# A change to a kernel

A Trainium2 kernel in raw Bass. Each change is traced through the code before it is run; then its result is given, and at the end why.

## The inputs

From the reference program:

~~~python
kernel_name = 'mk_macaron_d1_jaxref_r8_867f2d'
_drawn_inputs = setup_inputs
def setup_inputs(seed: int=0):
    np.random.seed(seed)
    _w = jnp.asarray
    def _L0_attn_setup():
        import jax, jax.numpy as jnp
        import numpy as np
        B, L, D = (2, 256, 128)
        H, HD = (16, 64)
        LD = 32
        key = jax.random.key(seed)
        ks = jax.random.split(key, 6)
        s = lambda fan_in: 1.0 / np.sqrt(fan_in)
        x_bld = jax.random.normal(ks[0], (B, L, D), dtype=jnp.float32)
        Wq = jax.random.normal(ks[1], (D, H, HD), dtype=jnp.float32) * s(D)
        Wkv_down = jax.random.normal(ks[2], (D, LD), dtype=jnp.float32) * s(D)
        Wk_up = jax.random.normal(ks[3], (LD, H, HD), dtype=jnp.float32) * s(LD)
        Wv_up = jax.random.normal(ks[4], (LD, H, HD), dtype=jnp.float32) * s(LD)
        Wout = jax.random.normal(ks[5], (H, HD, D), dtype=jnp.float32) * s(H * HD)
        return {'x_bld': x_bld, 'Wq': Wq, 'Wkv_down': Wkv_down, 'Wk_up': Wk_up, 'Wv_up': Wv_up, 'Wout': Wout}
    _L0_attn_in = _L0_attn_setup()
    def _L0_ffn_setup():
        import jax, jax.numpy as jnp
        import numpy as np
        INT4_QMAX = 7.0
        def simulate_quantize_int4(w):
            scale = jnp.max(jnp.abs(w)) / INT4_QMAX
            q = jnp.clip(jnp.round(w / scale), -8.0, 7.0)
            return q * scale
        key = jax.random.key(seed)
        k_x, k_w, k_bias, k_a, k_b = jax.random.split(key, 5)
        d_in, features, rank = (128, 128, 16)
        x = jax.random.normal(k_x, (4, 1024, d_in), dtype=jnp.float32)
        kernel = jax.random.normal(k_w, (d_in, features), dtype=jnp.float32)
        bias = jax.random.normal(k_bias, (features,), dtype=jnp.float32)
        a = jax.random.normal(k_a, (d_in, rank), dtype=jnp.float32) * (1.0 / np.sqrt(d_in))
        b = jax.random.normal(k_b, (rank, features), dtype=jnp.float32) * 0.01
        return {'x': x, 'kernel': kernel, 'bias': bias, 'a': a, 'b': b}
    _L0_ffn_in = _L0_ffn_setup()
    _d = {'L0_attn_x_bld': _L0_attn_in['x_bld'], 'L0_attn_Wq': _L0_attn_in['Wq'], 'L0_attn_Wkv_down': _L0_attn_in['Wkv_down'], 'L0_attn_Wk_up': _L0_attn_in['Wk_up'], 'L0_attn_Wv_up': _L0_attn_in['Wv_up'], 'L0_attn_Wout': _L0_attn_in['Wout'], 'L0_ffn_kernel': _L0_ffn_in['kernel'], 'L0_ffn_bias': _L0_ffn_in['bias'], 'L0_ffn_a': _L0_ffn_in['a'], 'L0_ffn_b': _L0_ffn_in['b']}
    _x0 = _d['L0_attn_x_bld']
    _d['L0_attn_x_bld'] = jax.random.normal(jax.random.fold_in(jax.random.key(seed), 1), (16, 512, 128), dtype=_x0.dtype)
    del _x0
    return _d
def setup_inputs(seed=0):
    import zlib
    import numpy as np
    out = dict(_drawn_inputs(seed))
    spreads = {}
    factors = {'L0_ffn_a': 8.0, 'L0_ffn_b': 8.0}
    for name, (base, spread) in spreads.items():
        noise = np.random.default_rng([zlib.crc32(name.encode()), seed]).standard_normal(out[name].shape)
        drawn = base * np.exp(spread * noise) if base else spread * noise
        out[name] = jnp.asarray(drawn.astype(out[name].dtype))
    for name, factor in factors.items():
        out[name] = (out[name] * factor).astype(out[name].dtype)
    return out
~~~

## The kernel

This version passes the check below. Parts that the changes do not touch are left out, as marked.

~~~python
from contextlib import ExitStack
import concourse.bass as bass
from concourse import mybir
F32 = mybir.dt.float32
F32R = mybir.dt.float32r
ALU = mybir.AluOpType
# ... lines 7 to 13 stand in the diff
HG = P // LD
G = H // HG
# ... lines 16 to 18 left out
KS = 3 * LD
QUINT = 5
MASK_ROWS = -(-P // QUINT)
STEP_BITS = 26
# ... lines 23 to 28 stand in the diff
HALF = H // 2
RING = 3
# ... lines 31 to 34 left out
A_ORDER = ([(0, u) for u in HALF_UNITS] + [(1, u) for u in HALF_UNITS[:A_DELAY]] + [(0, None)]
           + [(1, u) for u in HALF_UNITS[A_DELAY:]] + [(1, None)])
A_UNITS = len(A_ORDER)
MAX_T = [A_ORDER.index((half, None)) for half in range(2)]
LAST_OF_HALF = [max(v for v, (of, u) in enumerate(A_ORDER) if of == half and u) for half in range(2)]
T_UNITS = 3
STEPS = G * TT
SHARED = [L // (L - P * j) for j in range(TT)]
SHARED = [n - n % 2 if n > 1 else 1 for n in SHARED]
GROUP_SCORES = sum(HG // n for n in SHARED)
SCORES = G * GROUP_SCORES
DMA = 16
Q_DMAS = 3 * HG
def wait_batch(eng, sem, t, off, per, k):
    if isinstance(t, int):
        if t * per + off * per + k > 0:
            eng.wait_ge(sem, t * per + off * per + k)
    else:
# ... lines 53 to 69 stand in the diff
    with ctx:
        def sb(name, shape, dt=F32):
            return ctx.enter_context(nc.sbuf_tensor(name, shape, dt))
        def sem(name):
            return ctx.enter_context(nc.semaphore(name))
        x_tiles = x.rearrange("b (i p) d -> b p i d", p=P)
        out_tiles = out.rearrange("b (i p) d -> b p i d", p=P)
        wq_in = sb("wq_in", [P, H * HD])
        wk_in = sb("wk_in", [LD, H * HD])
        wv_in = sb("wv_in", [LD, H * HD])
        wout_in = sb("wout_in", [P, H // 2, D])
        wkv3 = sb("wkv3", [P, 3, LD])
        ffn_in = sb("ffn_in", [P, D])
        a_in = sb("a_in", [P, RANK])
        b_in = sb("b_in", [RANK, D])
        half_bias = sb("half_bias", [P, D])
        identity = sb("identity", [P, P])
        ones = sb("ones", [P, P])
        neg_half = sb("neg_half", [P, TT])
        group_ones = sb("group_ones", [P, G, LD])
        wq_t = sb("wq_t", [P, H // 2, D])
        wk_t = sb("wk_t", [P, H // 2, LD])
        wv_t = sb("wv_t", [P, H // 2, LD])
        a_t = sb("a_t", [RANK, P])
        w_query = sb("w_query", [P, H // 2, 2, LD])
        w_out = sb("w_out", [P, G, D])
        w_ffn = sb("w_ffn", [P, D])
        absmax = sb("absmax", [P, 4])
        quant = sb("quant", [P, 2, D])
        x_in = sb("x_in", [P, 2, TT, D])
        xb = sb("xb", [P, TT, D])
        x1 = sb("x1", [P, 2, TT, D])
        x1_back = sb("x1_back", [P, TT, D])
        x2 = sb("x2", [P, TT, D])
        x2b = sb("x2b", [P, TT, D])
        x3 = sb("x3", [P, TT, D])
        f_stats = sb("f_stats", [P, 2, TT, 6])
        f_mv = sb("f_mv", [P, 2, TT, 2])
        f_var = sb("f_var", [P, 2, TT])
        f_rstd = sb("f_rstd", [P, 2, TT])
        f_shift = sb("f_shift", [P, 2, TT])
        t_stats = sb("t_stats", [P, TT, 6])
        t_mv = sb("t_mv", [P, TT, 2])
        t_var = sb("t_var", [P, TT])
        t_rstd = sb("t_rstd", [P, TT])
        t_shift = sb("t_shift", [P, 2, TT])
        xn = sb("xn", [P, TT, D])
        xn_t = sb("xn_t", [P, L])
        xn3 = sb("xn3", [P, TT, D])
        xn3_t = sb("xn3_t", [P, L])
        q_high = sb("q_high", [P, G, L], F32R)
        q_low = sb("q_low", [P, G, L], F32R)
        lat_staged = sb("lat_staged", [P, TT, LD])
        keys_staged = sb("keys_staged", [KS, L], F32R)
        q_stack = [sb(f"q_stack{i}", [KM, H, L], F32R) for i in range(2)]
        keys = [sb(f"keys{i}", [KM, KEY_BLOCKS, P], F32R) for i in range(2)]
# ... lines 126 to 129 left out
        probs = [sb(f"probs{i}", [P, HG, L]) for i in range(BUFS)]
        den = sb("den", [P, L])
        den_inv = sb("den_inv", [P, L])
# ... lines 133 to 140 stand in the diff
        w_loaded = sem("w_loaded")
        const_made = sem("const_made")
        w_pe = sem("w_pe")
        w_dve = sem("w_dve")
        w_chain = sem("w_chain")
        x_loaded = [sem("x_loaded0"), sem("x_loaded1")]
        xb_made = sem("xb_made")
        f_dve = sem("f_dve")
        f_moments = sem("f_moments")
        f_pool = sem("f_pool")
        f_rstd_made = sem("f_rstd_made")
        f_normed = sem("f_normed")
        f_full = sem("f_full")
        f_free = sem("f_free")
# ... lines 155 to 157 left out
        x1_loaded = sem("x1_loaded")
        q_stacked = [sem("q_stacked0"), sem("q_stacked1")]
        keys_landed = sem("keys_landed")
        lat_landed = sem("lat_landed")
        a_full = sem("a_full")
# ... lines 163 to 169 stand in the diff
        p_ready = sem("p_ready")
        pv_done = sem("pv_done")
        y_full = sem("y_full")
        y_free = sem("y_free")
        den_free = sem("den_free")
        den_made = sem("den_made")
        y_normed = sem("y_normed")
        t_dve = sem("t_dve")
        t_moments = sem("t_moments")
        t_pool = sem("t_pool")
        t_rstd_made = sem("t_rstd_made")
        x2b_made = sem("x2b_made")
        t_normed = sem("t_normed")
        t_full = sem("t_full")
        t_free = sem("t_free")
        out_stored = sem("out_stored")
        waits_passed = sem("waits_passed")
        def wait_batch_alone(eng, sem, t, off, per, k):
            wait_batch(eng, sem, t, off, per, k)
            eng.sem_inc(waits_passed, 1)
# ... lines 190 to 192 left out
        def is_first(t):
            return isinstance(t, int) and t == -2
        def front_bank(t, u):
            own = (score0, score1, y_bank, den_bank)
            return own[u - 3] if is_first(t) and 3 <= u < 3 + G else aux
# ... lines 198 to 203 stand in the diff
            sp.dma_start(x_in[:, 0], x_tiles[0]).then_inc(x_loaded[0], DMA)
            for dst, src in (
                (ffn_in[:], ffn_w), (a_in[:], ffn_a), (b_in[:], ffn_b),
# ... lines 207 to 225 stand in the diff
                    wait_batch_alone(sp, a_free, t, 1 - half, A_UNITS, MAX_T[half] + 1)
                    dst = q_stack[(1 + half + par) % 2][KC:KM, half * HALF:(half + 1) * HALF, :]
                    sp.dma_start(dst.rearrange("o h (i q) -> o (h i) q", q=P).bitcast(F32),
# ... lines 229 to 243 left out
                if prep:
                    wait_batch_alone(sp, f_free, t, 2, F_UNITS, 2)
                    sp.dma_start(out_tiles[t + 2], x1[:, par]).then_inc(x1_saved[par], DMA)
# ... lines 247 to 258 stand in the diff
                    place_max(0)
                if end:
# ... lines 261 to 271 stand in the diff
            for saved in x1_saved:
                sp.wait_ge(saved, DMA * B // 2)
        @block.gpsimd
        def _(pool):
# ... lines 276 to 280 left out
            nc.gpsimd.affine_select(out=identity[:], in_=identity[:], compare_op=ALU.not_equal, fill=1.0, base=0,
                                    pattern=[[-1, P]], channel_multiplier=1).then_inc(const_made, 1)
            for g in range(G):
                nc.gpsimd.memset(group_ones[:, g, g::G], 1.0).then_inc(const_made, 1)
# ... lines 285 to 311 stand in the diff
                    wait_batch_alone(pool, moments, t, off, per, per)
                    nc.gpsimd.tensor_scalar(var, mv[:, :, 1], EPS, None, ALU.add).then_inc(chain, 1)
                    nc.gpsimd.tensor_scalar(shift[:, 0], mv[:, :, 0], -1.0, None, ALU.mult).then_inc(chain, 1)
# ... lines 315 to 323 left out
                def scale_y(g):
                    wait_batch(pool, den_made, t, -1, TT + G, TT + 1 + g)
                    if g == 0:
                        wait_batch(pool, y_free, t, -1, G, G)
                    nc.gpsimd.tensor_tensor(y_norm[:, g, :], y_sb[:, g, :], y_norm[:, g, :], ALU.mult).then_inc(y_normed, 1)
# ... lines 329 to 335 stand in the diff
                        scale_and_bias(f_moments, 2, 2, f_mv[:, 1], f_var[:, 1], f_rstd[:, 1], f_shift,
                                       f_pool, 4, f_rstd_made)
# ... lines 338 to 346 left out
                    if attend:
                        n = min(P, L)
                        wait_batch_alone(pool, exp_done, t, 0, SCORES, score_unit(s, HG - 1) + 1)
# ... lines 350 to 359 stand in the diff
                                                ALU.add).then_inc(x2b_made, 1)
# ... lines 361 to 366 stand in the diff
                    n, heads = L - P * (s % TT), SHARED[s % TT]
                    if e % heads:
                        return
                    u = score_unit(s, e)
                    wait_batch(act, s_full, t, 0, SCORES, u + 1)
                    if e == 0:
                        wait_batch(act, pv_done, t, 0, STEPS, s - BUFS + 1)
                    nc.scalar.activation(probs[s % BUFS][:, e:e + heads, 0:n],
                                         scores[u % 2][:, 0:heads * n].rearrange("p (e q) -> p e q", e=heads),
                                         ACT.Exp).then_inc(exp_done, 1)
# ... lines 377 to 380 left out
                def normalise(dst, src, rstd, shift, tiles):
                    for i in tiles:
                        last = nc.scalar.activation(dst[:, i, :], src[:, i, :], ACT.Identity, bias=shift[:, 1, i:i + 1],
# ... lines 384 to 403 stand in the diff
                    if prep and s - 1 in FRONT_AT:
                        u = FRONT_AT.index(s - 1)
                        wait_batch(act, f_full, t, 2, F_UNITS, u + 1)
# ... lines 407 to 411 left out
                        elif u == 3 + G:
                            wait_batch(act, keys_landed, t, 2, DMA, 0)
                            nc.scalar.activation(keys_staged[:], front_bank(t, u)[0:KS, :], ACT.Copy).then_inc(kh_made, 1)
                        elif u == 4 + G:
# ... lines 416 to 421 stand in the diff
                        normalise(xn3, x2, t_rstd, t_shift, range(TT // 2, TT)).then_inc(t_normed, 1)
                    if attend:
# ... lines 424 to 426 left out
                    if s >= LAG and (s - LAG + 1) % TT == 0 and attend:
# ... lines 428 to 433 stand in the diff
            pe.wait_ge(ffn_loaded, 4 * DMA)
            pe.wait_ge(const_made, 5 + G)
# ... lines 436 to 461 stand in the diff
                    g, j = divmod(s, TT)
                    n, heads = L - P * j, SHARED[j]
                    if e % heads:
                        return
                    u = score_unit(s, e)
                    if e == 0 and j == 0 and g % 2 == 0:
                        wait_batch(pe, max_landed[g // 2], t, 0, DMA, DMA)
                    wait_batch(pe, exp_done, t, 0, SCORES, u - 1)
                    for i in range(heads):
                        last = nc.tensor.matmul(scores[u % 2][:, i * n:(i + 1) * n], keys[par][:, PLAIN_BLOCK[j], :],
# ... lines 472 to 493 left out
                def max_unit(v):
                    half, unit = A_ORDER[v]
                    off, bank = 1, ring[v % RING]
                    if v == MAX_T[1]:
                        off = 0
                    wait_batch(pe, a_free, t, off, A_UNITS, v - RING + 1)
                    if unit is None:
                        wait_batch(pe, max_made, t, off, 2, half + 1)
                        nc.tensor.transpose(bank[0:MAX_TILES, 0:P], maxima[:, half * MAX_TILES:(half + 1) * MAX_TILES],
                                            identity[:]).then_inc(a_full, 1)
                        return
                    if v in (0, MAX_T[0] - A_DELAY):
                        wait_batch(pe, q_stacked[half], t, 1, Q_DMAS * DMA, Q_DMAS * DMA)
# ... lines 507 to 513 stand in the diff
                            blocks = slice(DIAG_BLOCK[0], DIAG_BLOCK[0] + 1)
                        elif j == 1:
                            blocks = slice(PLAIN_BLOCK[0], DIAG_BLOCK[1] + 1, DIAG_BLOCK[1] - PLAIN_BLOCK[0])
                        elif j == 2:
                            blocks = slice(DIAG_BLOCK[2], PLAIN_BLOCK[1] + 1)
                        else:
                            blocks = slice(PLAIN_BLOCK[0], DIAG_BLOCK[3] + 1)
                        n = P * (j + 1)
                        last = nc.tensor.matmul(bank[:, col:col + n], q_stack[1 - par][0:KC, half * HALF + h, j * P:(j + 1) * P],
                                                keys[1 - par][0:KC, blocks, :], start=True, stop=True)
                        col += n
                    last.then_inc(a_full, 1)
# ... lines 526 to 570 left out
                def tail_unit(u):
                    tail_waits(u)
                    if u == 1:
                        wait_batch(pe, t_normed, t, -1, 1, 1)
                        for i in range(TT):
                            last = nc.tensor.transpose(aux[:, i * P:(i + 1) * P], xn3[:, i, :], identity[:])
                    else:
                        for i in range(TT):
                            last = nc.tensor.matmul(aux[:, i * D:(i + 1) * D], xn3_t[:, i * P:(i + 1) * P], w_ffn[:],
                                                    start=True, stop=True)
# ... lines 581 to 590 stand in the diff
                    if attend:
# ... lines 592 to 611 left out
                    if s == TAIL_AT[0]:
                        for i in range(TT):
                            if end:
                                project_out(i)
# ... lines 616 to 621 stand in the diff
            dve.wait_ge(ffn_loaded, 4 * DMA)
            nc.vector.tensor_scalar(half_bias[:], half_bias[:], 0.5, None, ALU.mult).then_inc(w_dve, 1)
# ... lines 624 to 637 left out
            dve.wait_ge(w_pe, 1)
            nc.vector.tensor_copy(a_t[:], score0[0:RANK, 0:P])
# ... lines 640 to 650 stand in the diff
            link(nc.vector.tensor_scalar(quant[:, 1], quant[:, 0], -ROUND, QMAX, ALU.add, ALU.min))
            link(nc.vector.tensor_scalar(quant[:, 0], quant[:, 1], -QMAX - 1.0, absmax[:, 3:4], ALU.max, ALU.mult))
            link(nc.vector.tensor_tensor(quant[:, 1], score0[:, 0:D], quant[:, 0], ALU.add))
            nc.vector.tensor_scalar(w_ffn[:], quant[:, 1], 0.5, None, ALU.mult).then_inc(w_dve, 1)
            dve.wait_ge(f_rstd_made, 1)
            for i in range(TT):
# ... lines 657 to 671 stand in the diff
                    for i in range(TT):
                        last = nc.vector.bn_stats(stats[:, i, :], src[:, i, :])
                    last.then_inc(chain, 1)
                def moments(stats, mv, chain, per, k, off, done):
                    wait_batch_alone(dve, chain, t, off, per, k)
                    for i in range(TT):
                        last = nc.vector.bn_aggr(mv[:, i, :], stats[:, i, :])
                    last.then_inc(done, 1)
                def max_unit(v):
                    half, unit = A_ORDER[v]
# ... lines 682 to 688 stand in the diff
                        return
                    h, j = half * HALF + unit[0][0], unit[0][1]
                    if j == 3:
                        out, seg = maxima[:, h * TT + j:h * TT + j + 1], bank[:]
                    elif j == 2:
                        out, seg = block_max[:, h, :], bank[:].rearrange("q (b k) -> q b k", k=P)
                    else:
                        out, seg = maxima[:, h * TT + j:(h + 2) * TT:TT], bank[:].rearrange("q (e k) -> q e k", e=2)
                    nc.vector.tensor_reduce(out, seg, AX.X, ALU.max).then_inc(a_free, 1)
                    if v == LAST_OF_HALF[half]:
                        heads = slice(half * HALF, (half + 1) * HALF)
                        rows = maxima[:].rearrange("q (h j) -> q h j", j=TT)
                        wait_batch(dve, a_free, t, 1, A_UNITS, v + 1)
                        nc.vector.tensor_reduce(rows[:, heads, 2], block_max[:, heads, 0:3], AX.X, ALU.max)
                        nc.vector.tensor_copy(rows[:, heads, 0], block_max[:, heads, 3]).then_inc(max_made, 1)
                def invert(k):
                    if k == 0:
                        wait_batch(dve, den_free, t, -1, 1, 1)
                    part = slice(k * P, (k + 1) * P)
                    nc.vector.reciprocal(den_inv[:, part], den[:, part]).then_inc(den_made, 1)
                def spread(g):
                    if g == 0:
                        wait_batch_alone(dve, den_made, t, -1, TT + G, TT)
# ... lines 712 to 756 stand in the diff
                        nc.vector.tensor_tensor(q_low[:, g, :], front_bank(t, 3 + g)[:], q_high[:, g, :].bitcast(F32),
                                                ALU.subtract).then_inc(f_free, 1)
                    if prep and s == FRONT_AT[3 + G] + 1:
                        wait_batch(dve, kh_made, t, 2, 1, 1)
# ... lines 761 to 791 stand in the diff
            rounds(dve, one_round)
# ... lines 793 to 813 left out
~~~

## The check

Each version is built for the chip and then run in the instruction-level simulator with its race detector on. The run must end, and the outputs must be finite and agree with the reference within bounds. A version can fail by a data race, a semaphore race, a deadlock, NaN or inf, wrong values, a read of memory that it has not written, or a refusal by the build. The simulator fills memory that was never written with NaN and refuses most reads of bytes that still belong to an earlier tile.

## Change 1, to the kernel above

~~~diff
--- before.py
+++ after.py
@@ -7,7 +7,7 @@
 ACT = mybir.ActivationFunctionType
 AX = mybir.AxisListType
 P = 128
-B, L, D = 16, 512, 128
+B, L, D = 8, 512, 128
 H, HD, LD = 16, 64, 32
 RANK = 16
 TT = L // P
@@ -23,6 +23,7 @@
 KC = KS + MASK_ROWS
 KM = KC + 1
 KEY_BLOCKS = 8
+MASK_STEPS = 2 * QUINT + 8 + 2 * TT
 DIAG_BLOCK = [5, 6, 0, 4]
 PLAIN_BLOCK = [1, 2, 3, 7]
 F_UNITS = 9
@@ -53,17 +54,20 @@
         eng.wait_ge(sem, t * per + (off * per + k))
 def nth(par):
     return DMA // 2, DMA - DMA // 2 * par
-A_SHARE = [0, 2, 2, 2, 2, 2, 3, 4, 3, 3, 3, 4, 3, 3, 3, 2]
-assert sum(A_SHARE) == A_UNITS - 1 and len(A_SHARE) == STEPS
+A_AT = [[], [0, 3], [0, 3], [0, 3], [0, 3], [0, 3], [0, 2, 4], [0, 2, 5, 7], [0, 2, 4], [0, 2, 4], [0, 2, 4], [0, 1, 3, 4],
+        [0, 2, 4], [0, 2, 4], [0, 2, 4], [0, 3]]
+assert sum(len(at) for at in A_AT) == A_UNITS - 1 and len(A_AT) == STEPS
 def units_of(s):
-    first = sum(A_SHARE[:s])
-    return list(range(first, first + A_SHARE[s]))
+    first = sum(len(at) for at in A_AT[:s])
+    return list(range(first, first + len(A_AT[s])))
 def score_unit(s, e):
     g, j = divmod(s, TT)
     return g * GROUP_SCORES + sum(HG // n for n in SHARED[:j]) + e // SHARED[j]
 FRONT_AT = [1, 2, 5, 6, 8, 9, 11, 13, 14]
 TAIL_AT = [7, 10, 12]
 LAG = 2
+INVERT_AT = [LAG, LAG + 1]
+SPREAD_AT = [LAG + 2, LAG + 3]
 BUFS = 4
 def macaron_block(nc, x, wq, wkv_down, wk_up, wv_up, wout, ffn_w, ffn_bias, ffn_a, ffn_b, out):
     ctx = ExitStack()
@@ -133,8 +137,8 @@
         y_sb = sb("y_sb", [P, G, L])
         y_norm = sb("y_norm", [P, G, L])
         banks = [ctx.enter_context(nc.psum_tensor(f"bank{i}", [P, L], F32)) for i in range(8)]
-        mask_q = probs[0][0:MASK_ROWS, 0, 0:P]
-        mask_keys = probs[1][:, 0:2, :].rearrange("r e (b k) -> r (e b) k", k=P)
+        mask_q = probs[0][KS:KC, 0, 0:P]
+        mask_k = probs[1][KS:KC, 0, 0:P]
         ring, (aux, score0, score1, y_bank, den_bank) = banks[:RING], banks[RING:]
         scores = [score0, score1]
         ffn_loaded = sem("ffn_loaded")
@@ -163,7 +167,7 @@
         a_free = sem("a_free")
         max_made = sem("max_made")
         mask_made = sem("mask_made")
-        mask_landed = sem("mask_landed")
+        mask_kept = sem("mask_kept")
         max_landed = [sem("max_landed0"), sem("max_landed1")]
         s_full = sem("s_full")
         exp_done = sem("exp_done")
@@ -198,6 +202,16 @@
         def rounds(eng, one_round):
             for t in range(-2, B + 1):
                 one_round(t, t % 2)
+        def stack_head(eng, par, half, e):
+            g0 = 2 * half
+            for part, src in enumerate((q_high, q_high, q_low)):
+                dst = q_stack[par][part * LD:(part + 1) * LD, g0 * HG:(g0 + 2) * HG, :]
+                dst = dst.rearrange("c (g e) l -> c g e l", e=HG)[:, :, e, :]
+                eng.dma_start(dst.bitcast(F32), src[e * LD:(e + 1) * LD, g0:g0 + 2, :].bitcast(F32)).then_inc(q_stacked[half], DMA)
+        def place_keys(eng, par):
+            staged = keys_staged[:].rearrange("c (b k) -> c b k", k=P).bitcast(F32)
+            for to, of in ((slice(1, 5), slice(0, 4)), (slice(5, 7), slice(0, 2)), (slice(0, 8, 7), slice(2, 4))):
+                eng.dma_start(keys[par][0:KS, to, :].bitcast(F32), staged[:, of, :]).then_inc(keys_landed, DMA)
         block = ctx.enter_context(nc.Block())
         @block.sync
         def _(sp):
@@ -207,19 +221,6 @@
                 (half_bias[:], ffn_bias.rearrange("(o f) -> o f", o=1).broadcast_to([P, D])),
             ):
                 sp.dma_start(dst, src).then_inc(ffn_loaded, DMA)
-            for dst, src in (
-                (wq_in[:], wq.rearrange("d h k -> d (h k)")),
-                (wk_in[:], wk_up.rearrange("c h k -> c (h k)")),
-                (wv_in[:], wv_up.rearrange("c h k -> c (h k)")),
-                (wout_in[:], wout.rearrange("(g e) k o -> (e k) g o", e=2)),
-                (wkv3[:, 0, :], wkv_down), (wkv3[:, 1, :], wkv_down), (wkv3[:, 2, :], wkv_down),
-            ):
-                sp.dma_start(dst, src).then_inc(w_loaded, DMA)
-            sp.wait_ge(mask_made, 2 * QUINT + 9)
-            for i in range(2):
-                sp.dma_start(keys[i][KS:KM].bitcast(F32), mask_keys[0:MASK_ROWS + 1]).then_inc(mask_landed, DMA)
-                sp.dma_start(q_stack[i][KS:KC].rearrange("r h (i q) -> r (h i) q", q=P).bitcast(F32),
-                             mask_q[:, None, :].broadcast_to([MASK_ROWS, H * TT, P])).then_inc(mask_landed, DMA)
             def one_round(t, par):
                 attend, top, prep, end = stages(t)
                 def place_max(half):
@@ -247,12 +248,8 @@
                 def stack_queries(half):
                     wait_batch_alone(sp, f_free, t, 2, F_UNITS, 3 + 2 * (half + 1))
                     wait_batch_alone(sp, s_full, t, 0, SCORES, SCORES // 2 * (half + 1))
-                    g0 = 2 * half
                     for e in range(HG):
-                        for part, src in enumerate((q_high, q_high, q_low)):
-                            dst = q_stack[par][part * LD:(part + 1) * LD, g0 * HG:(g0 + 2) * HG, :]
-                            dst = dst.rearrange("c (g e) l -> c g e l", e=HG)[:, :, e, :]
-                            sp.dma_start(dst.bitcast(F32), src[e * LD:(e + 1) * LD, g0:g0 + 2, :].bitcast(F32)).then_inc(q_stacked[half], DMA)
+                        stack_head(sp, par, half, e)
                 if prep:
                     stack_queries(0)
                 if top:
@@ -261,11 +258,10 @@
                     wait_batch_alone(sp, t_free, t, -1, T_UNITS, 3)
                     sp.dma_start(out_tiles[t - 1], x3[:]).then_inc(out_stored, DMA)
                 if prep:
-                    wait_batch_alone(sp, f_free, t, 2, F_UNITS, 8)
-                    wait_batch_alone(sp, s_full, t, 0, SCORES, SCORES)
-                    staged = keys_staged[:].rearrange("c (b k) -> c b k", k=P).bitcast(F32)
-                    for to, of in ((slice(1, 5), slice(0, 4)), (slice(5, 7), slice(0, 2)), (slice(0, 8, 7), slice(2, 4))):
-                        sp.dma_start(keys[par][0:KS, to, :].bitcast(F32), staged[:, of, :]).then_inc(keys_landed, DMA)
+                    if not is_first(t):
+                        wait_batch_alone(sp, f_free, t, 2, F_UNITS, 8)
+                        wait_batch_alone(sp, s_full, t, 0, SCORES, SCORES)
+                        place_keys(sp, par)
                     stack_queries(1)
             rounds(sp, one_round)
             sp.wait_ge(out_stored, DMA * B)
@@ -285,27 +281,34 @@
                 pool.wait_ge(const_made, 6 + g)
             for r in range(QUINT):
                 nc.gpsimd.memset(mask_q[:, r::QUINT], 2.0 ** (STEP_BITS * (2 - r))).then_inc(mask_made, 1)
-            nc.gpsimd.memset(mask_keys[:], 1.0).then_inc(mask_made, 1)
-            pool.wait_ge(mask_made, QUINT + 1)
+            pool.wait_ge(mask_made, QUINT)
             nc.gpsimd.affine_select(out=mask_q, in_=mask_q, compare_op=ALU.is_ge, fill=0.0, base=0,
                                     pattern=[[1, P]], channel_multiplier=-QUINT).then_inc(mask_made, 1)
-            nc.gpsimd.memset(mask_keys[0:MASK_ROWS], 0.0).then_inc(mask_made, 1)
-            pool.wait_ge(mask_made, QUINT + 3)
+            pool.wait_ge(mask_made, QUINT + 1)
             nc.gpsimd.affine_select(out=mask_q, in_=mask_q, compare_op=ALU.is_ge, fill=0.0, base=QUINT - 1,
                                     pattern=[[-1, P]], channel_multiplier=QUINT).then_inc(mask_made, 1)
-            first = mask_keys[0:MASK_ROWS, DIAG_BLOCK[0], :]
-            for r in range(QUINT):
-                nc.gpsimd.memset(first[:, r::QUINT], -2.0 ** (STEP_BITS * (r - 2) - 6)).then_inc(mask_made, 1)
-            pool.wait_ge(mask_made, 2 * QUINT + 4)
-            nc.gpsimd.affine_select(out=first, in_=first, compare_op=ALU.is_ge, fill=-2.0 ** 74, base=QUINT - 1,
-                                    pattern=[[-1, P]], channel_multiplier=QUINT).then_inc(mask_made, 1)
-            pool.wait_ge(mask_made, 2 * QUINT + 5)
-            nc.gpsimd.affine_select(out=first, in_=first, compare_op=ALU.is_ge, fill=0.0, base=0,
-                                    pattern=[[1, P]], channel_multiplier=-QUINT).then_inc(mask_made, 1)
-            pool.wait_ge(mask_made, 2 * QUINT + 6)
-            for j in range(1, TT):
-                nc.gpsimd.tensor_copy(mask_keys[0:MASK_ROWS, DIAG_BLOCK[j], :], first).then_inc(mask_made, 1)
+            pool.wait_ge(mask_made, QUINT + 2)
             pool.wait_ge(w_dve, 1)
+            def mask_keys():
+                base = QUINT + 2
+                pool.wait_ge(xb_made, 1)
+                for i in range(2):
+                    nc.gpsimd.memset(keys[i][KS:KM].bitcast(F32), 1.0).then_inc(mask_made, 1)
+                for r in range(QUINT):
+                    nc.gpsimd.memset(mask_k[:, r::QUINT], -2.0 ** (STEP_BITS * (r - 2) - 6)).then_inc(mask_made, 1)
+                pool.wait_ge(mask_made, base + 2 + QUINT)
+                nc.gpsimd.affine_select(out=mask_k, in_=mask_k, compare_op=ALU.is_ge, fill=-2.0 ** 74, base=QUINT - 1,
+                                        pattern=[[-1, P]], channel_multiplier=QUINT).then_inc(mask_made, 1)
+                for i in range(2):
+                    nc.gpsimd.memset(keys[i][KS:KC].bitcast(F32), 0.0).then_inc(mask_made, 1)
+                pool.wait_ge(mask_made, base + 5 + QUINT)
+                nc.gpsimd.affine_select(out=mask_k, in_=mask_k, compare_op=ALU.is_ge, fill=0.0, base=0,
+                                        pattern=[[1, P]], channel_multiplier=-QUINT).then_inc(mask_made, 1)
+                pool.wait_ge(mask_made, base + 6 + QUINT)
+                for i in range(2):
+                    for block in DIAG_BLOCK:
+                        nc.gpsimd.tensor_copy(keys[i][KS:KC, block, :], mask_k).then_inc(mask_made, 1)
+                pool.wait_ge(mask_made, MASK_STEPS)
             def one_round(t, par):
                 attend, top, prep, end = stages(t)
                 def scale_and_bias(moments, per, off, mv, var, rstd, shift, chain, links, done):
@@ -329,7 +332,7 @@
                 for s in range(STEPS):
                     if is_first(t) and s == 0:
                         first_rstd(2)
-                    if t + 3 < B and s == STEPS - 1:
+                    if t + 3 < B and s == STEPS - 2:
                         first_rstd(3)
                     if prep and s == FRONT_AT[1] + 2:
                         wait_batch(pool, f_normed, t, 1, 2, 2)
@@ -350,10 +353,12 @@
                         diag = probs[s % BUFS][:, :, 0:n]
                         nc.gpsimd.affine_select(out=diag, in_=diag, compare_op=ALU.is_ge, fill=0.0, base=0,
                                                 pattern=[[0, HG], [1, n]], channel_multiplier=-1).then_inc(p_ready, 1)
-                    if prep and s == FRONT_AT[0]:
+                    if prep and s == 0:
                         wait_batch(pool, f_free, t, 1, F_UNITS, 2)
                         nc.gpsimd.tensor_tensor(xb[:], x_in[:, par], half_bias[:, None, :].broadcast_to([P, TT, D]),
                                                 ALU.add).then_inc(xb_made, 1)
+                    if is_first(t) and s == 0:
+                        mask_keys()
                     if end and s == TAIL_AT[1]:
                         wait_batch(pool, t_free, t, -1, T_UNITS, 1)
                         nc.gpsimd.tensor_tensor(x2b[:], x2[:], half_bias[:, None, :].broadcast_to([P, TT, D]),
@@ -361,6 +366,21 @@
             rounds(pool, one_round)
         @block.scalar
         def _(act):
+            for dst, src in (
+                (wq_in[:], wq.rearrange("d h k -> d (h k)")),
+                (wk_in[:], wk_up.rearrange("c h k -> c (h k)")),
+                (wv_in[:], wv_up.rearrange("c h k -> c (h k)")),
+                (wout_in[:], wout.rearrange("(g e) k o -> (e k) g o", e=2)),
+                (wkv3[:, 0, :], wkv_down), (wkv3[:, 1, :], wkv_down), (wkv3[:, 2, :], wkv_down),
+            ):
+                act.dma_start(dst, src).then_inc(w_loaded, DMA)
+            def mask_queries(i):
+                for h in range(0, H, HG):
+                    last = nc.scalar.activation(q_stack[i][KS:KC, h:h + HG, :].rearrange("r h (i q) -> r (h i) q", q=P),
+                                                mask_q[:, None, :].broadcast_to([MASK_ROWS, HG * TT, P]), ACT.Copy)
+                last.then_inc(mask_kept, 1)
+            act.wait_ge(mask_made, QUINT + 2)
+            mask_queries(0)
             def one_round(t, par):
                 attend, top, prep, end = stages(t)
                 def exp(s, e):
@@ -384,20 +404,6 @@
                                                     scale=rstd[:, i:i + 1])
                     return last
                 for s in range(STEPS):
-                    if attend:
-                        exp(s, 0)
-                    if prep and s == FRONT_AT[2]:
-                        wait_batch(act, f_full, t, 2, F_UNITS, 1)
-                        wait_batch(act, f_rstd_made, t, 2, 2, 2)
-                        normalise(xn, x1[:, par], f_rstd[:, 1], f_shift, range(TT // 2))
-                    if end and s == TAIL_AT[1]:
-                        wait_batch(act, t_rstd_made, t, -1, 1, 1)
-                        normalise(xn3, x2, t_rstd, t_shift, range(TT // 2))
-                    if s == LAG and end:
-                        wait_batch(act, pv_done, t, -1, STEPS, STEPS)
-                        nc.scalar.activation(den[:], den_bank[:], ACT.Copy).then_inc(den_free, 1)
-                    if attend:
-                        exp(s, 1)
                     if end and s - 1 == TAIL_AT[1]:
                         wait_batch(act, t_full, t, -1, T_UNITS, 2)
                         nc.scalar.activation(xn3_t[:], aux[:], ACT.Copy).then_inc(t_free, 1)
@@ -416,6 +422,20 @@
                             wait_batch(act, lat_landed, t, 2, DMA, 0)
                             nc.scalar.activation(lat_staged[:].rearrange("p i c -> p (i c)"), front_bank(t, u)[:, 0:TT * LD],
                                                  ACT.Copy).then_inc(f_free, 1)
+                    if attend:
+                        exp(s, 0)
+                    if prep and s == FRONT_AT[2]:
+                        wait_batch(act, f_full, t, 2, F_UNITS, 1)
+                        wait_batch(act, f_rstd_made, t, 2, 2, 2)
+                        normalise(xn, x1[:, par], f_rstd[:, 1], f_shift, range(TT // 2))
+                    if end and s == TAIL_AT[1]:
+                        wait_batch(act, t_rstd_made, t, -1, 1, 1)
+                        normalise(xn3, x2, t_rstd, t_shift, range(TT // 2))
+                    if s == LAG and end:
+                        wait_batch(act, pv_done, t, -1, STEPS, STEPS)
+                        nc.scalar.activation(den[:], den_bank[:], ACT.Copy).then_inc(den_free, 1)
+                    if attend:
+                        exp(s, 1)
                     if prep and s == FRONT_AT[2]:
                         normalise(xn, x1[:, par], f_rstd[:, 1], f_shift, range(TT // 2, TT)).then_inc(f_normed, 1)
                     if end and s == TAIL_AT[1]:
@@ -428,6 +448,11 @@
                         read_y(0, (s - LAG) // TT)
                     if attend:
                         exp(s, 3)
+                if is_first(t):
+                    act.wait_ge(f_free, 8)
+                    place_keys(act, par)
+                if t == -1:
+                    mask_queries(1)
             rounds(act, one_round)
         @block.tensor
         def _(pe):
@@ -436,26 +461,29 @@
             nc.tensor.transpose(score0[0:RANK, 0:P], a_in[:], identity[:])
             pe.wait_ge(w_dve, 2)
             nc.tensor.transpose(score1[0:1, 0:P], absmax[:, 0:1], identity[:]).then_inc(w_pe, 1)
+            pe.wait_ge(w_dve, 3)
+            nc.tensor.matmul(score0[:, 0:D], a_t[:], b_in[:], start=True, stop=True)
+            nc.tensor.matmul(score1[:, 0:1], ones[0:1, :], absmax[0:1, 2:3], start=True, stop=True).then_inc(w_pe, 1)
             pe.wait_ge(w_loaded, 7 * DMA)
             for j in range(H // 2):
                 nc.tensor.transpose(ring[j // 4][:, (j % 4) * P:(j % 4 + 1) * P], wq_in[:, j * P:(j + 1) * P], identity[:])
                 nc.tensor.transpose(ring[2][:, j * LD:(j + 1) * LD], wk_in[:, j * P:(j + 1) * P], identity[0:LD, 0:LD])
                 last = nc.tensor.transpose(aux[:, j * LD:(j + 1) * LD], wv_in[:, j * P:(j + 1) * P], identity[0:LD, 0:LD])
             last.then_inc(w_pe, 1)
-            pe.wait_ge(w_dve, 3)
-            nc.tensor.matmul(score0[:, 0:D], a_t[:], b_in[:], start=True, stop=True)
-            nc.tensor.matmul(score1[:, 0:1], ones[0:1, :], absmax[0:1, 2:3], start=True, stop=True).then_inc(w_pe, 1)
-            pe.wait_ge(w_dve, 4)
-            for odd, (q_bank, o_bank) in enumerate(((ring[0], y_bank), (ring[1], den_bank))):
-                rows = slice(odd * HD, (odd + 1) * HD)
+            pe.wait_ge(w_dve, 5)
+            def weight_products():
                 for j in range(H // 2):
-                    e, g = (2 * j + odd) % HG, (2 * j + odd) // HG
-                    nc.tensor.matmul(q_bank[:, j * LD:(j + 1) * LD], wq_t[rows, j, :], wk_t[rows, j, :],
-                                     start=True, stop=True)
-                    last = nc.tensor.matmul(o_bank[e * LD:(e + 1) * LD, g * D:(g + 1) * D], wv_t[rows, j, :],
-                                            wout_in[rows, j, :], start=True, stop=True)
-            last.then_inc(w_pe, 1)
-            pe.wait_ge(w_dve, 5)
+                    for odd, (q_bank, o_bank) in enumerate(((ring[0], y_bank), (ring[1], den_bank))):
+                        rows = slice(odd * HD, (odd + 1) * HD)
+                        nc.tensor.matmul(q_bank[:, j * LD:(j + 1) * LD], wq_t[rows, j, :], wk_t[rows, j, :],
+                                         start=True, stop=True)
+                for j in range(H // 2):
+                    for odd, (q_bank, o_bank) in enumerate(((ring[0], y_bank), (ring[1], den_bank))):
+                        rows = slice(odd * HD, (odd + 1) * HD)
+                        e, g = (2 * j + odd) % HG, (2 * j + odd) // HG
+                        last = nc.tensor.matmul(o_bank[e * LD:(e + 1) * LD, g * D:(g + 1) * D], wv_t[rows, j, :],
+                                                wout_in[rows, j, :], start=True, stop=True)
+                last.then_inc(w_pe, 1)
             def one_round(t, par):
                 attend, top, prep, end = stages(t)
                 def score(s, e):
@@ -507,7 +535,10 @@
                     if v == 0:
                         wait_batch(pe, keys_landed, t, 1, 3 * DMA, 3 * DMA)
                         if isinstance(t, int) and t == -1:
-                            pe.wait_ge(mask_landed, 4 * DMA)
+                            pe.wait_ge(mask_kept, 1)
+                            pe.wait_ge(mask_made, 2 * QUINT + 8 + TT - 1)
+                        if isinstance(t, int) and t == 0:
+                            pe.wait_ge(mask_kept, 2)
                     col = 0
                     for h, j in unit:
                         if j == 0:
@@ -581,10 +612,9 @@
                     last.then_inc(t_full, 1)
                 for s in range(STEPS):
                     tiles = units_of(s) if top else []
-                    slots = 6 + (TT if s == TAIL_AT[0] else 0)
                     def max_units(slot):
-                        for n, v in enumerate(tiles):
-                            if n * slots // len(tiles) == slot:
+                        for v, at in zip(tiles, A_AT[s]):
+                            if at == slot:
                                 max_unit(v)
                     off, back = (0, s - LAG) if s >= LAG else (-1, s - LAG + STEPS)
                     weigh = attend if s >= LAG else end
@@ -616,6 +646,8 @@
                             max_units(6 + i)
                     if prep and s in FRONT_AT:
                         front_unit(FRONT_AT.index(s))
+                    if is_first(t) and s == FRONT_AT[1]:
+                        weight_products()
             rounds(pe, one_round)
         @block.vector
         def _(dve):
@@ -640,11 +672,6 @@
             link(nc.vector.tensor_reduce(absmax[0:1, 1:2], score1[0:1, 0:P], AX.X, ALU.max))
             nc.vector.tensor_scalar(absmax[0:1, 2:3], absmax[0:1, 1:2], 1.0 / QMAX, None, ALU.mult).then_inc(w_dve, 1)
             dve.wait_ge(w_pe, 2)
-            for i in range(2):
-                nc.vector.tensor_copy(wq_t[:, i * 4:(i + 1) * 4, :].rearrange("p j d -> p (j d)"), ring[i][:])
-            nc.vector.tensor_copy(wk_t[:].rearrange("p j c -> p (j c)"), ring[2][:, 0:H // 2 * LD])
-            nc.vector.tensor_copy(wv_t[:].rearrange("p j c -> p (j c)"), aux[:, 0:H // 2 * LD]).then_inc(w_dve, 1)
-            dve.wait_ge(w_pe, 3)
             link(nc.vector.tensor_copy(absmax[:, 3:4], score1[:, 0:1]))
             link(nc.vector.reciprocal(absmax[:, 1:2], absmax[:, 3:4]))
             link(nc.vector.tensor_scalar(quant[:, 0], ffn_in[:], absmax[:, 1:2], ROUND, ALU.mult, ALU.add))
@@ -657,15 +684,21 @@
                 last = nc.vector.tensor_scalar(xn[:, i, :], x_in[:, 0, i, :], f_mv[:, 0, i, 0:1], f_rstd[:, 0, i:i + 1],
                                                ALU.subtract, ALU.mult)
             last.then_inc(f_normed, 1)
-            dve.wait_ge(w_pe, 4)
-            for odd, (q_bank, o_bank) in enumerate(((ring[0], y_bank), (ring[1], den_bank))):
-                last = nc.vector.tensor_scalar(w_query[:, :, odd, :],
-                                               q_bank[:, 0:H // 2 * LD].rearrange("p (j c) -> p j c", c=LD),
-                                               HD ** -0.5, None, ALU.mult)
-                for e in (odd, odd + 2):
-                    rows = slice(e * LD, (e + 1) * LD)
-                    last = nc.vector.tensor_copy(w_out[rows].rearrange("p g o -> p (g o)"), o_bank[rows, :])
-            last.then_inc(w_dve, 1)
+            dve.wait_ge(w_pe, 3)
+            for i in range(2):
+                nc.vector.tensor_copy(wq_t[:, i * 4:(i + 1) * 4, :].rearrange("p j d -> p (j d)"), ring[i][:])
+            nc.vector.tensor_copy(wk_t[:].rearrange("p j c -> p (j c)"), ring[2][:, 0:H // 2 * LD])
+            nc.vector.tensor_copy(wv_t[:].rearrange("p j c -> p (j c)"), aux[:, 0:H // 2 * LD]).then_inc(w_dve, 1)
+            def keep_products():
+                dve.wait_ge(w_pe, 4)
+                for odd, (q_bank, o_bank) in enumerate(((ring[0], y_bank), (ring[1], den_bank))):
+                    nc.vector.tensor_scalar(w_query[:, :, odd, :],
+                                            q_bank[:, 0:H // 2 * LD].rearrange("p (j c) -> p j c", c=LD),
+                                            HD ** -0.5, None, ALU.mult)
+                    for e in (odd, odd + 2):
+                        rows = slice(e * LD, (e + 1) * LD)
+                        last = nc.vector.tensor_copy(w_out[rows].rearrange("p g o -> p (g o)"), o_bank[rows, :])
+                last.then_inc(w_dve, 1)
             def one_round(t, par):
                 attend, top, prep, end = stages(t)
                 def statistics(src, stats, chain):
@@ -682,7 +715,7 @@
                     off, bank = 1, ring[v % RING]
                     if v == MAX_T[1]:
                         off = 0
-                    wait_batch_alone(dve, a_full, t, off, A_UNITS, v + 1)
+                    wait_batch(dve, a_full, t, off, A_UNITS, v + 1)
                     if unit is None:
                         wait_batch(dve, max_landed[half], t, 1 - half, DMA, 0)
                         nc.vector.tensor_scalar(max_t[half][:], bank[0:MAX_TILES, 0:P], -1.0, None, ALU.mult).then_inc(a_free, 1)
@@ -712,45 +745,46 @@
                     nc.vector.stream_shuffle(y_norm[:, g, :], den_inv[:], [g] * LD).then_inc(den_made, 1)
                 for s in range(STEPS):
                     tiles = units_of(s) if top else []
-                    for v in tiles[:1]:
-                        max_unit(v)
-                    if t + 3 < B and s == STEPS - 2:
-                        wait_batch(dve, x_loaded[1 - par], t, 3, *nth(1 - par))
-                        statistics(x_in[:, 1 - par], f_stats[:, 0], f_dve)
-                        moments(f_stats[:, 0], f_mv[:, 0], f_dve, 2, 1, 3, f_moments)
-                    if prep and s == 0 and not is_first(t):
-                        wait_batch(dve, f_rstd_made, t, 2, 2, 1)
-                        wait_batch(dve, f_full, t, 1, F_UNITS, 3)
-                        for i in range(TT):
-                            last = nc.vector.tensor_scalar(xn[:, i, :], x_in[:, par, i, :], f_mv[:, 0, i, 0:1],
-                                                           f_rstd[:, 0, i:i + 1], ALU.subtract, ALU.mult)
-                        last.then_inc(f_normed, 1)
                     if prep and s == FRONT_AT[1] + 1:
                         wait_batch(dve, f_full, t, 2, F_UNITS, 2)
                         wait_batch(dve, xb_made, t, 2, 1, 1)
                         wait_batch(dve, x1_saved[par], t, 0, *nth(par))
                         nc.vector.tensor_tensor(x1[:, par].rearrange("p i d -> p (i d)"), aux[:],
                                                 xb[:].rearrange("p i d -> p (i d)"), ALU.add).then_inc(f_free, 1)
-                    if end:
-                        if s == LAG:
-                            invert(0)
-                        elif s == LAG + 2:
-                            invert(3)
-                        elif s == LAG + 3:
-                            spread(2)
-                        elif s == TAIL_AT[0] + 1:
-                            wait_batch(dve, t_full, t, -1, T_UNITS, 1)
-                            wait_batch(dve, x1_loaded, t, -1, DMA, DMA)
-                            nc.vector.tensor_tensor(x2[:].rearrange("p i d -> p (i d)"), aux[:],
-                                                    x1_back[:].rearrange("p i d -> p (i d)"), ALU.add).then_inc(t_free, 1)
-                        elif s == TAIL_AT[2] + 1:
-                            wait_batch(dve, t_full, t, -1, T_UNITS, 3)
-                            wait_batch(dve, x2b_made, t, -1, 1, 1)
-                            wait_batch(dve, out_stored, t, -1, DMA, 0)
-                            nc.vector.tensor_tensor(x3[:].rearrange("p i d -> p (i d)"), aux[:],
-                                                    x2b[:].rearrange("p i d -> p (i d)"), ALU.add).then_inc(t_free, 1)
-                    for v in tiles[1:2]:
+                    if end and s == TAIL_AT[0] + 1:
+                        wait_batch(dve, t_full, t, -1, T_UNITS, 1)
+                        wait_batch(dve, x1_loaded, t, -1, DMA, DMA)
+                        nc.vector.tensor_tensor(x2[:].rearrange("p i d -> p (i d)"), aux[:],
+                                                x1_back[:].rearrange("p i d -> p (i d)"), ALU.add).then_inc(t_free, 1)
+                    if end and s == TAIL_AT[2] + 1:
+                        wait_batch(dve, t_full, t, -1, T_UNITS, 3)
+                        wait_batch(dve, x2b_made, t, -1, 1, 1)
+                        wait_batch(dve, out_stored, t, -1, DMA, 0)
+                        nc.vector.tensor_tensor(x3[:].rearrange("p i d -> p (i d)"), aux[:],
+                                                x2b[:].rearrange("p i d -> p (i d)"), ALU.add).then_inc(t_free, 1)
+                    for v in tiles[:1]:
                         max_unit(v)
+                    if t + 3 < B and s == STEPS - 3:
+                        wait_batch(dve, x_loaded[1 - par], t, 3, *nth(1 - par))
+                        statistics(x_in[:, 1 - par], f_stats[:, 0], f_dve)
+                        moments(f_stats[:, 0], f_mv[:, 0], f_dve, 2, 1, 3, f_moments)
+                    if t + 3 < B and s == STEPS - 1:
+                        wait_batch(dve, f_rstd_made, t, 3, 2, 1)
+                        wait_batch(dve, f_full, t, 2, F_UNITS, 3)
+                        for i in range(TT):
+                            last = nc.vector.tensor_scalar(xn[:, i, :], x_in[:, 1 - par, i, :], f_mv[:, 0, i, 0:1],
+                                                           f_rstd[:, 0, i:i + 1], ALU.subtract, ALU.mult)
+                        last.then_inc(f_normed, 1)
+                    if prep and s == FRONT_AT[1] + 1:
+                        wait_batch(dve, f_free, t, 2, F_UNITS, 2)
+                        statistics(x1[:, par], f_stats[:, 1], f_dve)
+                        moments(f_stats[:, 1], f_mv[:, 1], f_dve, 2, 2, 2, f_moments)
+                    if is_first(t) and s == FRONT_AT[1] + 1:
+                        keep_products()
+                    if end and s == TAIL_AT[0] + 1:
+                        wait_batch(dve, t_free, t, -1, T_UNITS, 1)
+                        statistics(x2, t_stats, t_dve)
+                        moments(t_stats, t_mv, t_dve, 1, 1, -1, t_moments)
                     if prep and s - 1 in FRONT_AT[3:3 + G]:
                         g = FRONT_AT.index(s - 1) - 3
                         wait_batch(dve, qh_made, t, 2, G, g + 1)
@@ -761,31 +795,19 @@
                         low = keys_staged[LD:2 * LD, :]
                         nc.vector.tensor_tensor(low, front_bank(t, 3 + G)[LD:2 * LD, :], low.bitcast(F32),
                                                 ALU.subtract).then_inc(f_free, 1)
-                    if prep and s == FRONT_AT[1] + 1:
-                        wait_batch(dve, f_free, t, 2, F_UNITS, 2)
-                        statistics(x1[:, par], f_stats[:, 1], f_dve)
-                    if end and s == TAIL_AT[0] + 1:
-                        wait_batch(dve, t_free, t, -1, T_UNITS, 1)
-                        statistics(x2, t_stats, t_dve)
-                    if end and s == LAG + 2:
-                        spread(0)
-                    if end and s == LAG + 3:
-                        spread(3)
+                    for v in tiles[1:2]:
+                        max_unit(v)
+                    if end and s in INVERT_AT:
+                        invert(2 * INVERT_AT.index(s))
+                    if end and s in SPREAD_AT:
+                        spread(2 * SPREAD_AT.index(s))
                     for v in tiles[2:3]:
                         max_unit(v)
-                    if prep and s == FRONT_AT[1] + 1:
-                        moments(f_stats[:, 1], f_mv[:, 1], f_dve, 2, 2, 2, f_moments)
-                    if end and s == TAIL_AT[0] + 1:
-                        moments(t_stats, t_mv, t_dve, 1, 1, -1, t_moments)
-                    if end and s == LAG:
-                        invert(1)
-                    if end and s == LAG + 2:
-                        spread(1)
-                    for v in tiles[3:4]:
-                        max_unit(v)
-                    if end and s == LAG + 1:
-                        invert(2)
-                    for v in tiles[4:]:
+                    if end and s in INVERT_AT:
+                        invert(2 * INVERT_AT.index(s) + 1)
+                    if end and s in SPREAD_AT:
+                        spread(2 * SPREAD_AT.index(s) + 1)
+                    for v in tiles[3:]:
                         max_unit(v)
                     if attend and s == 0:
                         max_unit(MAX_T[1])
~~~

### Trace

1. The diff in order.
 - `B` goes from 16 to 8.
 - `MASK_STEPS` = 26 is new.
 - `A_SHARE` becomes explicit slots `A_AT`.
 - `INVERT_AT` and `SPREAD_AT` are new.
 - `mask_q` and `mask_k` move to partitions 96..121 of `probs[0]` and `probs[1]`.
 - `mask_landed` becomes `mask_kept`.
 - `stack_head` and `place_keys` are factored out.
 - SP loses the weight loads, the mask DMAs and the first key placement. ACT gains the weight loads, `mask_queries` and the first `place_keys`.
 - Pool builds the key masks in `mask_keys()` in round -2. `xb` moves to s=0 and `first_rstd(3)` to s=14.
 - ACT does the tail and front copies before `exp(s, 0)`.
 - PE reorders startup and defers `weight_products` to s=2 of round -2.
 - DVE reorders startup, the early normalisation and the max units, and takes `keep_products` at s=3.

2. Batch count. `x_tiles = x.rearrange("b (i p) d -> b p i d", p=P)` takes its batch extent from the input, and setup draws `(16, 512, 128)`. Every engine runs `for t in range(-2, B + 1)`, which is now t=-2..8. The final store is `sp.dma_start(out_tiles[t - 1], x3[:])`. With `end` true from t=1, the last trip t=8 stores `out_tiles[7]`. The other store, `out_tiles[t + 2]`, runs under `prep`. It holds the intermediate x1 of batch t+2, and the DVE code ties `prep` to at most B batches (`t + 3 < B` for the next one). `sp.wait_ge(out_stored, DMA * B)` now waits for 128, which eight stores meet. Could anything else fill batches 8..15? Neither the added code nor any printed line does. Lines 793-813, left out, hold the remainder, but they are unchanged from a version in which one pass of B=16 covered the whole input. So eight of sixteen output batches receive no store.

3. Is the reduced B at least consistent inside? The final `x1_saved` waits are `DMA * B // 2` = 64 each: four saves per parity at 16. `x_loaded` uses `nth(par)` per two batches. Nothing hangs from B=8.

4. Pool mask counts. Five memsets and two selects give 7 = `QUINT + 2`. In `mask_keys`, two memsets give 9 and five more give 14, against a wait of 7+2+5=14. One select and two zero memsets give 17, against 17. One select gives 18, against 18. Eight copies give 26 = `MASK_STEPS`. Row 122 keeps 1.0 because the zeroing stops at `KC`. All starts are partition 96 with at most 27 partitions. `mask_k` is written on all 128 columns before it is copied. The counts hold.

5. PE waits only `mask_made` >= 2*5+8+4-1 = 21 at t=-1, yet j=3 reads blocks 1..4 of `keys[0]`, and block 4 is copy number 22. Is block 4 unordered? Pool passes `pool.wait_ge(mask_made, MASK_STEPS)` in round -2 at s=0, before its later `scale_and_bias(f_moments, 2, 2, ...)`. ACT waits `f_rstd_made` count 2 at s=5 and signals `f_normed`. PE's third front unit transposes that `xn`, and DVE's wait for `f_full` 3 before reusing `xn` fits this. PE therefore reaches round -1 after count 26. This holds through the chain, not through the short wait.

6. Query mask. ACT waits `mask_made` 7, then copies 26 partitions into `q_stack[0]`. `mask_queries(1)` runs at the end of t=-1, before ACT's own first `exp` overwrites `probs[0]` at t=0; the Trainium skill gives ScalarE a strict FIFO queue. PE at t=0 waits `mask_kept` 2 before reading `q_stack[1]`. The values are powers of two or zero, so the write as F32R loses nothing.

7. First key placement. ACT waits `f_free` 8 after its own ninth-unit copy. Could that ninth increment stand in for DVE's eighth? Units 7 and 8 both use `aux`, and the lat copy follows `f_full` 9. PE's own wait before reusing `aux` is left out but unchanged. `keys_landed` gets 48 from ACT, and PE waits 48 at t=-1 before SP's batch-1 placement can see `f_free` 17. Two issuers share the semaphore, but in order.

8. Startup semaphores. `w_dve`: 1 half bias, 2 absmax, 3 scaled maximum, 4 `w_ffn`, 5 `wq_t`/`wk_t`/`wv_t`, 6 products. `w_pe`: 1 transpose, 2 small matmuls, 3 large transposes, 4 products. PE waits 3 before using `a_t` and 5 before the rounds, so `aux` and the ring banks have been read. DVE needs `w_pe` 3 only after normalising `xn`. There is no cycle. The products write ring 0, ring 1, `y_bank` and `den_bank` at s=2. The front units use the last two at s=9 and s=11, after DVE's s=3 reads. PE's wait for count 6 is in left-out lines, and the number is unchanged.

9. Max slots. The old formula gives 0,3 for two units, 0,2,4 for three, 0,1,3,4 for four, and 0,2,5,7 at s=7 with ten slots. `A_AT` equals these, with total 41. DVE takes tiles 0, 1, 2 and the rest in ascending order. Ring depth 3 stays served.

10. Early normalisation. At s=15 DVE waits `f_rstd_made` for batch t+3, fed by Pool at s=14 from DVE's s=13 moments. It also waits `f_full` 3 of batch t+2, so `xn` is free. For t=-2 these are counts 3 and 3. Inverts 0..3 precede spreads 0..3, so `den_made` 4 and then 5+g match Pool. The `xb` write at s=0 has its batch loaded through `f_moments`, and its old reader is gone through `f_free`.

11. ACT copies moved ahead of `exp(s, 0)` depend on PE's units at s-1, which need only earlier exponentials. No cycle appears.

12. Weighing. The synchronisation traced holds, with the short wait of 21 the thinnest place. The loop bound is another matter: on every schedule output batches 8..15 are never stored. Unwritten memory is NaN in the simulator, so the run is expected to end and the output check to meet NaN. A left-out wrapper that shapes the output by B would make it a different refusal, which is less likely.

Verdict before the run: it produces NaN or inf (chance of passing: 14 in 100).

### Result

The version failed with a data race.

~~~text
RaceCondition: Single-core race (core 0)
WRITE(probs0) without proper synchronization with prior op READ(probs0) which is Activation instruction #42, but this WRITE is only synchronized with Activation instructions through #37.
Prior Instruction I-1363 : ACT Activation out=[dt.float32r@q_stack1_set+792576:[[8192, 26], [1, 2048]]] in=[dt.float32@probs0_set+196608:[[2048, 26], [0, 16], [1, 128]], 0, 1, 0] func=ActivationFunctionType.Copy  update:S[mask_kept]++1
Current Instruction I-1365 : ACT Activation wait:S[s_full]>=1 out=[dt.float32@probs0_set:[[2048, 128], [1, 512]]] in=[dt.float32@bank4_set:[[512, 128], [1, 512]], 0, 1, 0] func=ActivationFunctionType.Exp  update:S[exp_done]++1
~~~

## Trying a fix

The message's prior operation is I-1363, the last copy of `mask_queries(1)`: it reads 26 partitions of `probs0` and raises `mask_kept`. I-1365 is ACT's first `exp` of t=0, which overwrites `probs0` while holding only `s_full` >= 1. ACT is known complete through Activation #37, short of #42. Issue order on one engine does not order this write behind that read, so step 6 fails there. The change set it off by making ACT read `mask_q` from `probs[0]`. A repair needs #42's completion before t=0; waiting right behind `mask_queries(1)` supplies it and covers `mask_queries(0)` too. `probs[1]` is already covered by Pool's wait for `MASK_STEPS`. Step 2's `B` = 8 is a separate fault: sixteen batches are drawn, so that line returns to 16.

~~~diff
--- before.py
+++ after.py
@@ -8,5 +8,5 @@
 AX = mybir.AxisListType
 P = 128
-B, L, D = 8, 512, 128
+B, L, D = 16, 512, 128
 H, HD, LD = 16, 64, 32
 RANK = 16
@@ -454,4 +454,5 @@
                 if t == -1:
                     mask_queries(1)
+                    act.wait_ge(mask_kept, 2)
             rounds(act, one_round)
         @block.tensor
~~~

`mask_kept` reaches 2 only when the last copy of `mask_queries(1)` completes, so `exp` can no longer overtake it. Only ACT's earlier instructions feed that count, hence no deadlock. Restoring sixteen batches gives every output a store and matches the rounds of the passing version. The remaining risk is a race hidden so far: the short `mask_made` wait of 21, which rests on a chain, or an early `xn` or front copy in later rounds. Chance of passing: 80 in 100.

The patched version passed the check.

The run confirms that, with both edits, nothing else fails the check; it was not run on a chip. The wait cures the race: the probability write now follows the finished mask copies. It gives up only ACT's freedom to start that `exp` earlier; a wait inside `exp` would serve too. Setting `B` back to 16 takes back one line of the change. No run tested either edit alone, so the need for that one is not proven.

## Why change 1 failed

The rule comes from the message: with no drain between, an earlier ScalarE read counts as finished for a later write on the same engine only through a completion that the later write has waited for, directly or through a chain. Before the change, SP's DMAs read `mask_q` and PE waited for `mask_landed` at `4 * DMA` in round -1, ahead of every score of round 0, so `s_full` carried that order to `exp`.

Whether a chip is harmed is unclear. The Trainium skill's page on VectorE measures stale same-engine reads after writes, ScalarE's accumulator output included; the pair here is a write after a read.

The trace in hindsight. Step 6 went wrong: it named the exact pair and closed it because ScalarE's queue is strict FIFO. Queue order was taken for completion order. Its next sentence, "PE at t=0 waits `mask_kept` 2", is true for the read of `q_stack[1]`, but that wait does not guard the overwrite. `A_AT[0]` is `[]`, so the wait falls at s=1, while `exp(0, 0)` needs only the s=0 score. Following `s_full` back would have found no wait for the second `mask_kept`. The lines in which PE issues the scores are left out; the message bears this out, since the `exp` that waits for `s_full` >= 1 is synchronised only through Activation #37.

Step 12's "The synchronisation traced holds" is false for the same reason, and its thinnest place was this pair rather than the wait of 21. Steps 2 and 12 made B=8 the first failure. The mismatch with the drawn 16 batches is real on the page, but the race stopped the check first. No run shows that batches 8..15 stay unwritten or come out as NaN; the patched version has `B, L, D = 16, 512, 128`.

Step 5's counts hold: 21 does not cover block 4's copy, number 22. The patched version keeps that short wait and passes.

To carry over. When a constant is parked in a buffer that is later reused, trace the first overwrite's waits back to the last read's increment, even where both run on ScalarE. Queue order did not satisfy this checker.
